# A change to a kernel

A Trainium2 kernel in raw Bass. Each change is traced through the code before it is run; then its result is given, and at the end why.

## The inputs

From the reference program:

~~~python
kernel_name = 'mk_seq_preln_d2_jaxref_r4_ee9c2b'
~~~

The reference program's inputs, by name, type and shape:

~~~text
L0_attn_x: float32 [8, 512, 512]
L0_attn_Wq: float32 [512, 512]
L0_attn_Wk: float32 [512, 512]
L0_attn_Wv: float32 [512, 512]
L0_attn_Wo: float32 [512, 512]
L0_ffn_gate_w: float32 [8, 512]
L0_ffn_w_gate: float32 [8, 256, 512]
L0_ffn_w_up: float32 [8, 256, 512]
L0_ffn_w_down: float32 [8, 512, 256]
L0_ffn_sh_gate: float32 [512, 512]
L0_ffn_sh_up: float32 [512, 512]
L0_ffn_sh_down: float32 [512, 512]
L0_ffn_se_gate_w: float32 [1, 512]
L1_attn_weight_qkv: float32 [1536, 512]
L1_attn_weight_out: float32 [512, 512]
L1_ffn_gate_w: float32 [512, 64]
L1_ffn_bias: float32 [64]
L1_ffn_w_gate: float32 [64, 512, 192]
L1_ffn_w_up: float32 [64, 512, 192]
L1_ffn_w_down: float32 [64, 192, 512]
L1_ffn_ws_gate: float32 [512, 192]
L1_ffn_ws_up: float32 [512, 192]
L1_ffn_ws_down: float32 [192, 512]
~~~

## The kernel

This version passes the check below. Parts that the changes do not touch are left out, as marked.

~~~python
from contextlib import ExitStack
import concourse.bass as bass
from concourse import mybir
F32 = mybir.dt.float32
I32 = mybir.dt.int32
U32 = mybir.dt.uint32
ALU = mybir.AluOpType
ACT = mybir.ActivationFunctionType
AX = mybir.AxisListType
P = 128
C = 512
CC = C // P
TOKENS = 4096
TILES = TOKENS // P
LN_EPS = 1e-5
BATCHES = 8
SEQ = TOKENS // BATCHES
# ... lines 18 to 25 left out
    def __init__(self, eng, sem, base=0):
        self.eng, self.sem, self.base, self.n = eng, sem, base, 0
# ... lines 28 to 32 left out
def constants(nc, ctx, ident, ones):
    set_up = ctx.enter_context(nc.semaphore("constants_set"))
    with nc.Block() as block:
        @block.gpsimd
        def _(pool):
            nc.gpsimd.memset(ident[:], 0.0).then_inc(set_up, 1)
# ... lines 39 to 53 left out
def first_attention(nc, x_dram, wq, wk, wv, wo, X, ident, ones):
    with ExitStack() as ctx:
        sb = lambda name, shape: ctx.enter_context(nc.sbuf_tensor(name, shape, F32))
        sem = lambda name: ctx.enter_context(nc.semaphore(name))
        ps = lambda name, shape: ctx.enter_context(nc.psum_tensor(name, shape, F32))
# ... lines 59 to 63 left out
        eps = sb("a_eps", [P, 1])
        shift = sb("a_shift", [P, 1])
        carrier = sb("a_carrier", [P, 4])
# ... lines 67 to 75 left out
        pj = ps("a_pj", [P, 2, SEQ])
# ... lines 77 to 85 left out
        pj_full = sem("a_pj_full")
        pj_taken = [sem("a_pj_taken0"), sem("a_pj_taken1")]
# ... lines 88 to 108 left out
        def _(pool):
            nc.gpsimd.memset(eps[:], LN_EPS).then_inc(zeroed, 1)
# ... lines 111 to 124 left out
        def _(pe):
            def bank_free(n, b):
                pe.wait_ge(pj_taken[n % 2], b * (T_PER // 2) + ST // 2 + n // 2)
            def transposes(b, first):
                pe.wait_ge(xn_ready, b + 1)
                for c in range(CC):
# ... lines 131 to 133 left out
                    elif c >= 2:
                        pe.wait_ge(pj_taken[c % 2], 1)
                    for i in range(ST):
                        ins = pe.transpose(pj[:, c % 2, P * i:P * (i + 1)], xn[:, i, P * c:P * (c + 1)], ident[:])
                    ins.then_inc(pj_full, 1)
            def project(u, b):
# ... lines 140 to 148 left out
                ins.then_inc(pj_full, 1)
# ... lines 150 to 173 left out
            def outputs(b, u):
                pe.wait_ge(attn_ready, (b + 1) * QUADS)
                for i in range(ST):
# ... lines 177 to 180 left out
                    ins.then_inc(pj_full, 1)
            def batch(b, last):
                for k in range(2):
                    pe.wait_ge(pj_taken[k], b * (T_PER // 2) + 2)
                for u in range(12):
                    project(u, b)
                for k in range(2):
                    pe.wait_ge(pj_taken[k], b * (T_PER // 2) + 8)
# ... lines 189 to 207 left out
        def _(act):
            def root(b):
                act.wait_ge(var_ready, b + 1)
                nc.scalar.activation(std[:], mean_var[:, :, 1], ACT.Sqrt, bias=eps[:]).then_inc(std_ready, 1)
            def take_xnT(b, c, n):
                act.wait_ge(pj_full, n)
                nc.scalar.copy(xnT[:, c, :], pj[:, c % 2, :]).then_inc(pj_taken[c % 2], 1)
            def batch(b, last):
                for u in range(0, 12, 2):
                    kind, j = divmod(u, 4)
                    act.wait_ge(pj_full, b * T_PER + 4 + u + 1)
                    if kind == 0:
                        nc.scalar.mul(qT[:, j, :], pj[:, 0, :], ATTN_SCALE).then_inc(pj_taken[0], 1)
                    elif kind == 1:
                        for r in range(4):
                            ins = nc.scalar.copy(kT[32 * r:32 * r + 32, 4 * j + r, :], pj[32 * r:32 * r + 32, 0, :])
                        ins.then_inc(pj_taken[0], 1)
                    else:
                        nc.scalar.copy(v[:, j, :], pj[:, 0, :]).then_inc(pj_taken[0], 1)
# ... lines 227 to 248 left out
        def _(dve):
# ... lines 250 to 261 left out
            def take_xnT(c, n):
                dve.wait_ge(pj_full, n)
                dve.tensor_copy(xnT[:, c, :], pj[:, 1, :]).then_inc(pj_taken[1], 1)
# ... lines 265 to 274 left out
            def batch(b, last):
                steps = Steps(dve, dve_steps, b * PER_TURN + 2)
                for u in range(1, 12, 2):
                    kind, j = divmod(u, 4)
                    dve.wait_ge(pj_full, b * T_PER + 4 + u + 1)
                    if kind == 0:
                        dve.tensor_scalar(qT[:, j, :], pj[:, 1, :], ATTN_SCALE, None, ALU.mult).then_inc(pj_taken[1], 1)
                    elif kind == 1:
                        for r in range(4):
                            ins = dve.tensor_copy(kT[32 * r:32 * r + 32, 4 * j + r, :], pj[32 * r:32 * r + 32, 1, :])
                        ins.then_inc(pj_taken[1], 1)
                    else:
                        dve.tensor_copy(v[:, j, :], pj[:, 1, :]).then_inc(pj_taken[1], 1)
# ... lines 288 to 294 left out
                for i in range(ST):
                    dve.wait_ge(pj_full, b * T_PER + 4 + (12 if last else 16) + i + 1)
                    xt = X[:, bass.ds(b * ST + i, 1), :].rearrange("p t c -> p (t c)")
                    dve.tensor_tensor(xt, xt, pj[:, i % 2, :], ALU.add).then_inc(pj_taken[i % 2], 1)
# ... lines 299 to 312 left out
GROUP = 4
GROUPS = TILES // GROUP
# ... lines 315 to 318 left out
def tile_row(X, t):
    return X[:, bass.ds(t, 1), :].rearrange("p t c -> p (t c)")
def group_rows(x, g):
    return x.rearrange("(t p) c -> p t c", p=P)[:, GROUP * g:GROUP * (g + 1), :]
def first_ffn_shared(nc, X, ident, ones, before, gate_w, sh_gate, sh_up, sh_down, w_gate, w_up, w13, xs, table,
                     weight_all, slot_all, tile_expert, tile_slot, w_p):
    with ExitStack() as ctx:
        sb = lambda name, shape, dt=F32: ctx.enter_context(nc.sbuf_tensor(name, shape, dt))
        sem = lambda name: ctx.enter_context(nc.semaphore(name))
        ps = lambda name, shape: ctx.enter_context(nc.psum_tensor(name, shape, F32))
        w_g, w_u, w_d = (w_p[:, :, C * j:C * (j + 1)] for j in range(3))
        w_route = sb("b_wroute", [P, CC, E1 + 1])
        eps = sb("b_eps", [P, 1])
        carrier = sb("b_carrier", [P, 8])
        empty = sb("b_empty", [P, SLOTS1 // P], U32)
        zrow = sb("b_zrow", [P, C])
# ... lines 335 to 372 left out
        pj = ps("b_pj", [P, 2, C])
# ... lines 374 to 382 left out
        pj_full = sem("b_pj_full")
        pj_taken = [sem("b_pj_taken0"), sem("b_pj_taken1")]
# ... lines 385 to 399 left out
        def _(sp):
# ... lines 401 to 404 left out
            sp.dma_start(table.rearrange("(p s) one -> p (s one)", p=P), empty[:]).then_inc(rows_zeroed, 16)
            sp.dma_start(xs[TOKENS:ROWS, :], zrow[:]).then_inc(rows_zeroed, 16)
# ... lines 407 to 410 left out
            for g in range(GROUPS):
                sp.wait_ge(xn_ready, g + 1)
                sp.dma_start(group_rows(xs[0:TOKENS, :], g), xn[:]).then_inc(xn_stored, 16)
            sp.wait_ge(xn_stored, 16 * GROUPS)
            sp.wait_ge(rows_zeroed, 32)
        @block.gpsimd
        def _(pool):
            nc.gpsimd.memset(eps[:], LN_EPS).then_inc(set_up, 1)
            nc.gpsimd.memset(total[:], 0.0).then_inc(set_up, 1)
            nc.gpsimd.memset(zrow[:], 0.0).then_inc(set_up, 1)
            nc.gpsimd.iota(empty[:], [[0, SLOTS1 // P]], base=TOKENS, channel_multiplier=0).then_inc(set_up, 1)
# ... lines 422 to 431 left out
            def turn(g):
                pool.wait_ge(slots_ready, g + 1)
                pool.wait_ge(carried, g)
                nc.gpsimd.tensor_tensor(carrier[:, 0:1], eps[:], eps[:], ALU.add).then_inc(carried, 1)
# ... lines 436 to 443 left out
            pool.wait_ge(scattered, 16 * GROUPS * GROUP * TOP1)
        PJ = 8
        @block.tensor
        def _(pe):
            def bank_free(u, g):
                pe.wait_ge(pj_taken[u % 2], g * (PJ // 2) + 2 + u // 2)
            def transposes(g, first):
                pe.wait_ge(xn_ready, g + 1)
                for c in range(CC):
                    if not first:
                        bank_free(c, g - 1)
                    elif c >= 2:
                        pe.wait_ge(pj_taken[c % 2], 1)
                    for i in range(GROUP):
                        ins = pe.transpose(pj[:, c % 2, P * i:P * (i + 1)], xn[:, i, P * c:P * (c + 1)], ident[:])
                    ins.then_inc(pj_full, 1)
            def group(g, last):
                for k in range(2):
                    pe.wait_ge(pj_taken[k], g * (PJ // 2) + 2)
                pe.wait_ge(chosen_ready, g)
                for i in range(GROUP):
                    for c in range(CC):
                        ins = pe.matmul(lg[:, i, :], xnT[:, c, P * i:P * (i + 1)], w_route[:, c, :],
                                        start=(c == 0), stop=(c == CC - 1))
                ins.then_inc(lg_full, 1)
                for f in range(HSC1):
                    pe.wait_ge(h_ready, g * HSC1 + f - 1) if f >= 1 else pe.wait_ge(h_ready, g * HSC1)
                    for k, w in ((0, w_g), (1, w_u)):
                        for c in range(CC):
                            ins = pe.matmul(up[:, 2 * (f % 2) + k, :], w[:, c, P * f:P * (f + 1)], xnT[:, c, :],
                                            start=(c == 0), stop=(c == CC - 1))
                    ins.then_inc(up_full, 1)
                pe.wait_ge(chosen_ready, g + 1)
                pe.wait_ge(slots_ready, g)
                for i in range(GROUP + 1):
                    for j in range(min(i + 1, GROUP)):
                        ins = pe.matmul(cnt[:, i, :], ones[:, P:2 * P] if j == i else ones[:, 0:P], chosen[:, j, :],
                                        start=(j == 0), stop=(j == min(i, GROUP - 1)))
                ins.then_inc(cnt_full, 1)
                if not last:
                    transposes(g + 1, False)
                pe.wait_ge(h_ready, (g + 1) * HSC1)
                for i in range(GROUP):
                    bank_free((0 if last else 4) + i, g)
                    for f in range(HSC1):
                        ins = pe.matmul(pj[:, i % 2, :], hT[:, f, P * i:P * (i + 1)], w_d[:, f, :],
                                        start=(f == 0), stop=(f == HSC1 - 1))
                    ins.then_inc(pj_full, 1)
# ... lines 492 to 498 left out
        def _(act):
            def root(g):
                act.wait_ge(var_ready, g + 1)
                nc.scalar.activation(std[:], mean_var[:, :, 1], ACT.Sqrt, bias=eps[:]).then_inc(std_ready, 1)
            def take_xnT(c, n):
                act.wait_ge(pj_full, n)
                nc.scalar.copy(xnT[:, c, :], pj[:, c % 2, :]).then_inc(pj_taken[c % 2], 1)
            def group(g, last):
                act.wait_ge(gap_ready, g + 1)
                nc.scalar.activation(gates[:], gap[:], ACT.Sigmoid).then_inc(gates_ready, 1)
                if not last:
                    root(g + 1)
                for f in range(HSC1):
                    act.wait_ge(up_full, g * HSC1 + f + 1)
                    act.wait_ge(h_ready, g * HSC1 + f - 1) if f >= 1 else act.wait_ge(h_ready, g * HSC1)
                    nc.scalar.activation(sil[:, f % 2, :], up[:, 2 * (f % 2), :], ACT.Silu).then_inc(sil_ready, 1)
                if not last:
                    for c in (0, 2):
                        take_xnT(c, g * PJ + 4 + c + 1)
# ... lines 518 to 522 left out
            with act.Fori(1, GROUPS - 1) as g:
                group(g, False)
            group(GROUPS - 1, True)
        @block.vector
        def _(dve):
            def normalise(g, steps, first):
                layernorm_tiles(dve, steps, lambda i: tile_row(X, g * GROUP + i), stats, mean_var, GROUP,
                                carrier[:, 4:5], eps[:]).then_inc(var_ready, 1)
# ... lines 531 to 535 left out
                for i in range(GROUP):
                    ins = dve.tensor_scalar(xn[:, i, :], tile_row(X, g * GROUP + i),
                                            mean_var[:, i, 0:1], rstd[:, i:i + 1], ALU.subtract, ALU.mult)
                ins.then_inc(xn_ready, 1)
            def take_xnT(c, n):
                dve.wait_ge(pj_full, n)
                dve.tensor_copy(xnT[:, c, :], pj[:, 1, :]).then_inc(pj_taken[1], 1)
            def choose(g, steps):
# ... lines 544 to 546 left out
                dve.tensor_copy(carrier[:, 5:6], eps[:])
# ... lines 548 to 551 left out
                dve.tensor_copy(carrier[:, 6:7], eps[:])
# ... lines 553 to 567 left out
            def place_slots(g, steps):
                steps.mark(dve.tensor_tensor(base[:], total[:], region[:], ALU.add))
                dve.wait_ge(cnt_full, g + 1)
                steps.wait()
                steps.mark(dve.tensor_tensor(place[:], cnt[:, 0:GROUP, :],
                                             base[:].unsqueeze(1).broadcast_to([P, GROUP, E1]), ALU.add))
                steps.mark(dve.tensor_tensor(total[:], total[:], cnt[:, GROUP, :], ALU.add))
                steps.wait()
                for k in range(TOP1):
                    ins = dve.tensor_tensor(picked[:, :, k, :], onehot[:, :, k, :], place[:], ALU.mult)
                steps.mark(ins)
                steps.wait()
                steps.mark(dve.tensor_reduce(slot_f[:], picked[:], AX.X, ALU.add))
                steps.wait()
                dve.wait_ge(scattered, g * (16 * GROUP * TOP1))
                dve.tensor_copy(token_now[:], token_id[:, bass.ds(g * GROUP, GROUP)])
                dve.tensor_copy(slot_all_f[:, bass.ds(g * GROUP, GROUP), :], slot_f[:])
                dve.tensor_copy(expert_all[:, bass.ds(g * GROUP, GROUP), :], best_f[:])
                dve.tensor_copy(slot_now[:], slot_f[:]).then_inc(slots_ready, 1)
                dve.wait_ge(gates_ready, g + 1)
                steps.mark(dve.tensor_copy(weight_all[:, bass.ds(g * GROUP, GROUP), :], gates[:, :, 0:TOP1]))
            PER_TURN = 13
            def group(g, last):
                steps = Steps(dve, steps_sem, g * PER_TURN + 2)
                choose(g, steps)
                if not last:
                    normalise(g + 1, steps, False)
                for f in range(HSC1):
                    dve.wait_ge(sil_ready, g * HSC1 + f + 1)
                    dve.tensor_tensor(hT[:, f, :], sil[:, f % 2, :], up[:, 2 * (f % 2) + 1, :], ALU.mult)\
                        .then_inc(h_ready, 1)
                place_slots(g, steps)
                assert steps.n == PER_TURN - (2 if last else 0), steps.n
                if not last:
                    for c in (1, 3):
                        take_xnT(c, g * PJ + 4 + c + 1)
                for i in range(GROUP):
                    dve.wait_ge(pj_full, g * PJ + 4 + (0 if last else 4) + i + 1)
                    dve.scalar_tensor_tensor(out=tile_row(X, g * GROUP + i), in0=pj[:, i % 2, :],
                                             scalar=gates[:, i, 2:3], in1=tile_row(X, g * GROUP + i),
                                             op0=ALU.mult, op1=ALU.add).then_inc(pj_taken[i % 2], 1)
                return steps
# ... lines 610 to 613 left out
            group(0, False)
            with dve.Fori(1, GROUPS - 1) as g:
                group(g, False)
            steps = group(GROUPS - 1, True)
# ... lines 618 to 641 left out
            steps.mark(dve.tensor_scalar(past[:], t_expert[:], float(TOKENS // P), None, ALU.mult))
# ... lines 643 to 663 left out
def first_ffn_experts(nc, ident, w13, w13_loaded, w2, w_down, xs, table, ys, tile_expert, tile_slot, w_qkv, w_p,
                      qkv_loaded):
    with ExitStack() as ctx:
        sb = lambda name, shape, dt=F32: ctx.enter_context(nc.sbuf_tensor(name, shape, dt))
        sem = lambda name: ctx.enter_context(nc.semaphore(name))
        ps = lambda name, shape: ctx.enter_context(nc.psum_tensor(name, shape, F32))
        ids = sb("c_ids", [P, 2, 1], U32)
# ... lines 671 to 676 left out
        carrier = sb("c_carrier", [P, 2])
# ... lines 678 to 683 left out
        gathered = [sem("c_gathered0"), sem("c_gathered1")]
# ... lines 685 to 702 left out
                for p in range(2):
                    tile(ii, p, "")
            for p in range(2):
                tile(PAIRS1 - 1, p, "last")
# ... lines 707 to 712 stand in the diff
            sp.dma_start(w_p[:], w_qkv.rearrange("(c p) o -> p c o", p=P)).then_inc(qkv_loaded, 16)
        @block.gpsimd
        def _(pool):
            def load_ids(ii, p, start):
                slot = pool.value_load(tile_slot[0:1, bass.ds(ii * 2 + p, 1)], min_val=0, max_val=SLOTS1 - P)
                if not start:
                    pool.wait_ge(gathered[p], ii * 16)
                pool.dma_start(ids[:, p, :], table[bass.ds(slot, P), :]).then_inc(ids_loaded[p], 16)
            def tile(ii, p, which):
# ... lines 722 to 727 left out
                nc.gpsimd.tensor_tensor(carrier[:, 0:1], ident[:, 0:1], ident[:, 0:1], ALU.add).then_inc(carried, 1)
                nc.gpsimd.indirect_dma_start(xg[:, p, :], None, xs,
                                             bass.IndirectOffsetOnAxis(ap=ids[:, p, :], axis=0)).then_inc(gathered[p], 16)
# ... lines 731 to 733 left out
        def _(pe):
            def turn_x(ii, p, start):
                pe.wait_ge(gathered[p], ii * 16 + 16)
                if not start:
                    pe.wait_ge(xgT_ready, ii * 2 + p - 1)
                for c in range(CC):
                    ins = pe.transpose(xp[:, p, P * c:P * (c + 1)], xg[:, p, P * c:P * (c + 1)], ident[:])
                ins.then_inc(x_turned, 1)
            def load_expert(ii, p):
                return pe.value_load(tile_expert[0:1, bass.ds(ii * 2 + p, 1)], min_val=0, max_val=E1 - 1)
            def turn_h(ii, p, start):
# ... lines 745 to 747 left out
                for f in range(HC1):
                    ins = pe.transpose(hp[:, p, P * f:P * (f + 1)], h[:, p, P * f:P * (f + 1)], ident[:])
                ins.then_inc(h_turned, 1)
            def down(ii, p, start, e):
# ... lines 752 to 754 left out
                for f in range(HC1):
                    ins = pe.matmul(yp[:, p, :], hT[:, p, P * f:P * (f + 1)],
                                    w2[:, bass.ds(e * HC1 + f, 1), :].rearrange("p a c -> p (a c)"),
                                    start=(f == 0), stop=(f == HC1 - 1))
                ins.then_inc(y_full, 1)
            def tile(ii, p, which):
# ... lines 761 to 768 left out
                for c in range(CC):
                    ins = pe.matmul(up[:, p, :], xgT[:, p, P * c:P * (c + 1)],
                                    w13[:, bass.ds(e * CC + c, 1), :].rearrange("p a f -> p (a f)"),
# ... lines 772 to 787 left out
        def _(act):
            def take_x(ii, p, start):
# ... lines 790 to 792 left out
                nc.scalar.copy(xgT[:, p, :], xp[:, p, :]).then_inc(xgT_ready, 1)
            def store(ii, p):
                act.wait_ge(y_ready, ii * 2 + p + 1)
                act.dma_start(ys[bass.ds(ii * (2 * P) + p * P, P), :], y[:, p, :]).then_inc(stored[p], 16)
# ... lines 797 to 843 left out
def second_attention(nc, X, ident, ones, ys, slot_all, weight_all, w_out, w_p, qkv_loaded):
    with ExitStack() as ctx:
        sb = lambda name, shape, dt=F32: ctx.enter_context(nc.sbuf_tensor(name, shape, dt))
        sem = lambda name: ctx.enter_context(nc.semaphore(name))
        ps = lambda name, shape: ctx.enter_context(nc.psum_tensor(name, shape, F32))
        w_o = sb("d_wo", [P, CC, C])
        minus_half = sb("d_minus_half", [P, 1])
        carrier = sb("d_carrier", [P, 4])
# ... lines 852 to 874 left out
        gathered = [sem("d_gathered0"), sem("d_gathered1")]
# ... lines 876 to 902 left out
        def _(pool):
            nc.gpsimd.memset(minus_half[:], -0.5).then_inc(set_up, 1)
            pool.wait_ge(set_up, 1)
            def gather(m, l, slots):
# ... lines 907 to 910 left out
                nc.gpsimd.tensor_tensor(carrier[:, 0:1], minus_half[:], minus_half[:], ALU.add).then_inc(carried, 1)
                for t in range(TOP1):
                    nc.gpsimd.indirect_dma_start(y[:, t, :], None, ys, bass.IndirectOffsetOnAxis(
                        ap=slot_now[:, l, t:t + 1], axis=0)).then_inc(gathered[l % 2], 16)
# ... lines 915 to 977 left out
        def _(act):
            def take_x(n, l):
                act.wait_ge(x_turned, n + 1)
                nc.scalar.copy(xnT[:, l % 2, :], xp[:]).then_inc(xnT_ready, 1)
            def take_qkv(n, l, j, side, start):
# ... lines 983 to 987 left out
                else:
                    nc.scalar.copy(tile_row((k, v)[j - 1], side * POS + l), qkv_p[:, j, :]).then_inc(qkv_ready, 1)
# ... lines 990 to 992 left out
            def take_a(n, l):
                act.wait_ge(a_turned, n + 1)
                nc.scalar.copy(aoT[:, l % 2, :], ap[:]).then_inc(aoT_ready, 1)
# ... lines 996 to 1016 left out
        def _(dve):
            def tile(ch, l):
                return tile_row(X, ch + l // POS + (l % POS) * CHUNKS)
            def carry(column):
                dve.tensor_copy(carrier[:, column:column + 1], minus_half[:])
            def slots(ch, first):
                by_chunk = slot_all[:].rearrange("p (l ch) t -> p l ch t", ch=CHUNKS)
                if not first:
                    for p in range(2):
                        dve.wait_ge(gathered[p], ch * (16 * TOP1 * POS // 2))
                    carry(1)
                dve.tensor_copy(slot_now[:], by_chunk[:, :, bass.ds(ch, 1), :].rearrange("p l c t -> p l (c t)"))\
                    .then_inc(slots_ready, 1)
            def combine(ch, l, steps):
                m = ch * POS + l
                x = tile(ch, l)
                dve.wait_ge(gathered[l % 2], (ch * (POS // 2) + l // 2 + 1) * (16 * TOP1))
                for t in range(TOP1):
                    weight = weight_all[:, bass.ds(ch + l * CHUNKS, 1), t:t + 1].rearrange("p a b -> p (a b)")
# ... lines 1036 to 1062 left out
            def scores(n, l, side, start, steps):
# ... lines 1064 to 1067 left out
                steps.mark(dve.tensor_tensor(prod[:, 0:m, :], k[:, bass.ds(side * POS, m), :],
                                             q[:, l % Q_RING:l % Q_RING + 1, :].broadcast_to([P, m, C]), ALU.mult))
                steps.wait()
                steps.mark(dve.tensor_reduce(s[:, 0:m, :], prod[:, 0:m, :].rearrange("p m (h d) -> p m h d", h=HEADS),
                                             AX.X, ALU.add))
                steps.wait()
                steps.mark(dve.tensor_reduce(most[:], s[:, 0:m, :].rearrange("p m h -> p h m"), AX.X, ALU.max))
# ... lines 1075 to 1077 left out
            def average(n, l, side, steps):
                m = l + 1
                dve.wait_ge(e_ready, n + 1)
                steps.mark(dve.tensor_reduce(most[:], e[:, 0:m, :].rearrange("p m h -> p h m"), AX.X, ALU.add))
# ... lines 1082 to 1088 left out
                vs = v[:, bass.ds(side * POS, m), :].rearrange("p m (h d) -> p m h d", h=HEADS)
# ... lines 1090 to 1092 left out
                dve.tensor_reduce(ao[:, l % Q_RING, :], prod[:, 0:m, :].rearrange("p m c -> p c m"), AX.X, ALU.add)\
# ... lines 1094 to 1132 left out
CAP = 2 * (512 * TOP2 // E2)
SLOTS2 = E2 * CAP
ROWS2 = TOKENS + CAP
XC = C + E2
FAR = 3.0e38
NO_SLOT = 1.0e6
RING = 4
# ... lines 1140 to 1146 stand in the diff
        ps = lambda name, shape: ctx.enter_context(nc.psum_tensor(name, shape, F32))
        w_g = sb("e_wg", [P, CC, H2])
        w_u = sb("e_wu", [P, CC, H2])
        w_d = sb("e_wd", [P, 2, C])
        w_route = sb("e_wroute", [P, CC, E2])
        bias_all = sb("e_bias", [P, E2])
        eps = sb("e_eps", [P, 1])
        carrier = sb("e_carrier", [P, 12])
        empty = sb("e_empty", [E2, CAP], U32)
        zrow = sb("e_zrow", [CAP, XC])
        set_iota = sb("e_set_iota", [P, SETS])
        expert_iota = sb("e_expert_iota", [P, E2])
        region = sb("e_region", [P, E2])
        token_id = sb("e_token_id", [P, TILES])
        stats = sb("e_stats", [P, GROUP, 6])
# ... lines 1162 to 1167 stand in the diff
        hT = sb("e_hT", [P, 2, GROUP * P])
        sil = sb("e_sil", [P, 2, GROUP * P])
        score = sb("e_score", [P, GROUP, E2])
        biased = sb("e_biased", [P, GROUP, E2])
# ... lines 1172 to 1194 left out
        pj = ps("e_pj", [P, 2, C])
# ... lines 1196 to 1199 left out
        rows_set = sem("e_rows_set")
# ... lines 1201 to 1205 left out
        x_final = sem("e_x_final")
        x_stored = sem("e_x_stored")
        pj_full = sem("e_pj_full")
        pj_taken = [sem("e_pj_taken0"), sem("e_pj_taken1")]
        lg_full = sem("e_lg_full")
        score_ready = sem("e_score_ready")
        chosen_ready = sem("e_chosen_ready")
        weight_ready = sem("e_weight_ready")
# ... lines 1214 to 1219 left out
        steps_sem = sem("e_steps")
# ... lines 1221 to 1225 left out
        def _(sp):
            sp.dma_start(w_route[:], gate_w.rearrange("(c p) e -> p c e", p=P)).then_inc(w_loaded, 16)
            sp.dma_start(bias_all[:], bias.unsqueeze(0).broadcast_to([P, E2])).then_inc(w_loaded, 16)
            for dst, src in ((w_g, ws_gate), (w_u, ws_up)):
                sp.dma_start(dst[:], src.rearrange("(c p) o -> p c o", p=P)).then_inc(w_loaded, 16)
            for f in range(2):
                sp.dma_start(w_d[0:HP[f], f, :], ws_down[P * f:P * f + HP[f], :]).then_inc(w_loaded, 16)
# ... lines 1233 to 1239 stand in the diff
                    sp.dma_start(dst, src[e].rearrange("(p c) f -> p c f", c=n)).then_inc(ring_loaded[e], 16)
            for g in range(GROUPS):
                sp.wait_ge(xn_ready, g + 1)
                sp.dma_start(group_rows(xs[0:TOKENS, 0:C], g), xn[:]).then_inc(xn_stored, 16)
# ... lines 1244 to 1255 stand in the diff
                out, pattern, base=base, channel_multiplier=m,
                allow_small_or_imprecise_dtypes=True).then_inc(set_up, 1)
            nc.gpsimd.memset(eps[:], LN_EPS).then_inc(set_up, 1)
            nc.gpsimd.memset(total[:], 0.0).then_inc(set_up, 1)
            nc.gpsimd.memset(zrow[:], 0.0).then_inc(set_up, 1)
            iota(empty[:], [[1, CAP]], TOKENS, 0)
            iota(set_iota[:], [[1, SETS]], 0, 0)
            iota(expert_iota[:], [[1, E2]], 0, 0)
# ... lines 1264 to 1270 stand in the diff
                pool.wait_ge(carried, g)
                nc.gpsimd.tensor_tensor(carrier[:, 0:1], eps[:], eps[:], ALU.add).then_inc(carried, 1)
                for i in range(GROUP):
                    for k in range(TOP2):
                        nc.gpsimd.indirect_dma_start(
                            table, bass.IndirectOffsetOnAxis(ap=slot_now[:, i, k:k + 1], axis=0),
                            token_now[:, i:i + 1], None, bounds_check=SLOTS2 - 1, oob_is_err=False)\
                            .then_inc(scattered, 16)
            turn(0)
            with pool.Fori(1, GROUPS) as g:
                turn(g)
            pool.wait_ge(scattered, 16 * GROUPS * GROUP * TOP2)
        PJ = 8
        @block.tensor
        def _(pe):
            def bank_free(u, g):
                pe.wait_ge(pj_taken[u % 2], g * (PJ // 2) + 2 + u // 2)
            def transposes(g, first):
                pe.wait_ge(xn_ready, g + 1)
                for c in range(CC):
                    if not first:
                        bank_free(c, g - 1)
                    elif c >= 2:
                        pe.wait_ge(pj_taken[c % 2], 1)
                    for i in range(GROUP):
                        ins = pe.transpose(pj[:, c % 2, P * i:P * (i + 1)], xn[:, i, P * c:P * (c + 1)], ident[:])
                    ins.then_inc(pj_full, 1)
            def group(g, last):
                for k in range(2):
                    pe.wait_ge(pj_taken[k], g * (PJ // 2) + 2)
                for i in range(GROUP):
                    for c in range(CC):
                        ins = pe.matmul(lg[:, i, :], xnT[:, c, P * i:P * (i + 1)], w_route[:, c, :],
                                        start=(c == 0), stop=(c == CC - 1))
                ins.then_inc(lg_full, 1)
                for f in range(2):
                    pe.wait_ge(h_ready, g * 2)
                    for k, w in ((0, w_g), (1, w_u)):
                        for c in range(CC):
                            ins = pe.matmul(up[0:HP[f], f, k, :], w[:, c, P * f:P * f + HP[f]], xnT[:, c, :],
                                            start=(c == 0), stop=(c == CC - 1))
                    ins.then_inc(up_full, 1)
                if not last:
                    transposes(g + 1, False)
                pe.wait_ge(h_ready, g * 2 + 2)
                for i in range(GROUP):
                    bank_free((0 if last else 4) + i, g)
                    for f in range(2):
                        ins = pe.matmul(pj[:, i % 2, :], hT[0:HP[f], f, P * i:P * (i + 1)], w_d[0:HP[f], f, :],
                                        start=(f == 0), stop=(f == 1))
                    ins.then_inc(pj_full, 1)
                pe.wait_ge(chosen_ready, g + 1)
                pe.wait_ge(slots_ready, g)
                for i in range(GROUP + 1):
                    for j in range(min(i + 1, GROUP)):
                        ins = pe.matmul(cnt[:, i, :], ones[:, P:2 * P] if j == i else ones[:, 0:P], chosen[:, j, :],
                                        start=(j == 0), stop=(j == min(i, GROUP - 1)))
                ins.then_inc(cnt_full, 1)
            pe.wait_ge(w_loaded, 96)
            transposes(0, True)
            group(0, False)
            with pe.Fori(1, GROUPS - 1) as g:
                group(g, False)
            group(GROUPS - 1, True)
        @block.scalar
        def _(act):
            def root(g):
                act.wait_ge(var_ready, g + 1)
                nc.scalar.activation(std[:], mean_var[:, :, 1], ACT.Sqrt, bias=eps[:]).then_inc(std_ready, 1)
# ... lines 1340 to 1349 stand in the diff
                    nc.scalar.activation(sil[0:HP[f], f, :], up[0:HP[f], f, 0, :], ACT.Silu).then_inc(sil_ready, 1)
# ... lines 1351 to 1364 stand in the diff
            def carry(column):
                dve.tensor_copy(carrier[:, column:column + 1], eps[:])
            def statistics(g, steps):
                layernorm_tiles(dve, steps, lambda i: tile_row(X, g * GROUP + i), stats, mean_var, GROUP,
                                carrier[:, 4:5], eps[:]).then_inc(var_ready, 1)
            def normalise(g, steps, first):
# ... lines 1371 to 1375 left out
                for i in range(GROUP):
                    ins = dve.tensor_scalar(xn[:, i, :], tile_row(X, g * GROUP + i),
                                            mean_var[:, i, 0:1], rstd[:, i:i + 1], ALU.subtract, ALU.mult)
                ins.then_inc(xn_ready, 1)
            def take_xnT(c, n):
                dve.wait_ge(pj_full, n)
                dve.tensor_copy(xnT[:, c, :], pj[:, 1, :]).then_inc(pj_taken[1], 1)
# ... lines 1383 to 1387 left out
            def choose_sets(g, steps):
# ... lines 1389 to 1415 left out
                steps.mark(dve.tensor_reduce(set_kept[:], set_onehot[:].rearrange("p i k s -> p i s k"), AX.X, ALU.add))
# ... lines 1417 to 1424 left out
            def choose(g, steps):
# ... lines 1426 to 1441 left out
                dve.tensor_reduce(chosen[:], onehot[:].rearrange("p i k e -> p i e k"), AX.X, ALU.add)\
# ... lines 1443 to 1446 left out
                steps.mark(dve.tensor_reduce(weight_sum[:], weight[:], AX.X, ALU.add))
# ... lines 1448 to 1451 left out
                dve.scalar_tensor_tensor(out=weight_rows[:], in0=weight[:], scalar=ROUTE_SCALE,
                                         in1=weight_sum[:].unsqueeze(2).broadcast_to(G3), op0=ALU.mult, op1=ALU.mult)\
                    .then_inc(weight_ready, 1)
            def place_slots(g, steps):
                dve.wait_ge(cnt_full, g + 1)
                steps.mark(dve.tensor_tensor(place[:], cnt[:, 0:GROUP, :], total[:].unsqueeze(1).broadcast_to(G3),
                                             ALU.add))
                steps.wait()
                steps.mark(dve.tensor_tensor(total[:], total[:], cnt[:, GROUP, :], ALU.add))
                steps.mark(dve.scalar_tensor_tensor(out=fits[:], in0=place[:], scalar=float(CAP), in1=chosen[:],
                                                    op0=ALU.is_lt, op1=ALU.mult))
                steps.wait()
                steps.mark(dve.tensor_tensor(place[:], place[:], region[:].unsqueeze(1).broadcast_to(G3), ALU.add))
                steps.wait()
                steps.mark(dve.tensor_tensor(place[:], place[:], fits[:], ALU.mult))
                steps.wait()
                carry(10)
                for i in range(GROUP):
                    ins = dve.max(slot_top[:, i, :], place[:, i, :])
                steps.mark(ins)
                steps.wait()
                steps.mark(dve.tensor_scalar(slot_none[:], slot_top[:], 0.0, NO_SLOT, ALU.is_equal, ALU.mult))
                steps.wait()
                steps.mark(dve.scalar_tensor_tensor(out=slot_top[:], in0=slot_top[:], scalar=1.0, in1=slot_none[:],
                                                    op0=ALU.subtract, op1=ALU.add))
                steps.wait()
                dve.wait_ge(scattered, g * (16 * GROUP * TOP2))
                dve.tensor_scalar(token_now[:], token_id[:, bass.ds(g * GROUP, GROUP)], 0.0, None, ALU.add)
                dve.tensor_copy(slot_now[:], slot_top[:]).then_inc(slots_ready, 1)
            PER_TURN = 1 + 1 + 10 + 1 + 7 + 8
            def group(g, last):
                steps = Steps(dve, steps_sem, g * PER_TURN + 2)
                if not last:
                    statistics(g + 1, steps)
                    normalise(g + 1, steps, False)
                choose_sets(g, steps)
                hidden(g)
                if not last:
# ... lines 1490 to 1503 stand in the diff
            steps = Steps(dve, steps_sem)
            statistics(0, steps)
            normalise(0, steps, True)
            for c in (1, 3):
                take_xnT(c, c + 1)
            group(0, False)
# ... lines 1510 to 1517 stand in the diff
        ps = lambda name, shape: ctx.enter_context(nc.psum_tensor(name, shape, F32))
        ids_rows = sb("f_ids_rows", [E2, CAP], U32)
        ids_rows_f = sb("f_ids_rows_f", [E2, CAP])
        ids_f = sb("f_ids_f", [CAP, E2])
        ids = sb("f_ids", [CAP, ROWS_RING, 1], U32)
# ... lines 1523 to 1527 left out
        y = sb("f_y", [CAP, RING, C])
        carrier = sb("f_carrier", [P, 2])
# ... lines 1530 to 1538 left out
        gathered = [sem(f"f_gathered{r}") for r in range(ROWS_RING)]
        added = sem("f_added")
# ... lines 1541 to 1543 left out
        sil_ready = sem("f_sil_ready")
        h_ready = sem("f_h_ready")
        h_turned = sem("f_h_turned")
        hT_ready = sem("f_hT_ready")
# ... lines 1548 to 1554 stand in the diff
                expert(r, r, 0, "first")
            with eng.Fori(1, TURNS - 1) as t:
                for r in range(ROWS_RING):
                    expert(t * ROWS_RING + r, r, t, "")
# ... lines 1559 to 1562 left out
        def _(sp):
            sp.dma_start(ids_rows[:], table.rearrange("(e s) one -> e (s one)", e=E2)).then_inc(ids_loaded, 16)
        @block.gpsimd
        def _(pool):
            def gather(e, r, n):
                pool.wait_ge(ids_ready, e + 1)
                pool.wait_ge(carried, n)
                nc.gpsimd.tensor_tensor(carrier[:, 0:1], ident[:, 0:1], ident[:, 0:1], ALU.add).then_inc(carried, 1)
                nc.gpsimd.indirect_dma_start(xg[:, r, :], None, xs, bass.IndirectOffsetOnAxis(
                    ap=ids[:, r, :], axis=0)).then_inc(gathered[r], 16)
            def add(e, r, n):
                pool.wait_ge(y_ready, e + 1)
# ... lines 1575 to 1582 stand in the diff
                    add(e, r, e * 2 + AHEAD + 1)
                else:
                    add(e, r, E2 + e)
            for e in range(AHEAD):
# ... lines 1587 to 1597 stand in the diff
                pe.wait_ge(gathered[r], t * 16 + 16)
                if not start:
                    pe.wait_ge(xgT_ready, e - 1)
                rows = xg[:, r, 0:C].rearrange("s (p c) -> s c p", c=CC)
                for c in range(CC):
                    ins = pe.transpose(xp[:, r % 2, CAP * c:CAP * (c + 1)], rows[:, c, :], ident[0:CAP, 0:CAP])
                ins.then_inc(x_turned, 1)
            def turn_h(e, r, start):
# ... lines 1606 to 1609 left out
                for f in range(2):
                    ins = pe.transpose(hp[:, r % 2, CAP * f:CAP * (f + 1)], halves[:, f, :], ident[0:CAP, 0:CAP])
                ins.then_inc(h_turned, 1)
            def down(e, r, start):
# ... lines 1614 to 1616 left out
                for f in range(2):
                    ins = pe.matmul(yp[:, r % 2, :], hT[:, r % 2, CAP * f:CAP * (f + 1)], wd_ring[:, r % RING, f, :],
                                    start=(f == 0), stop=(f == 1))
                ins.then_inc(y_full, 1)
            def expert(e, r, t, which):
                first = which == "first" and r == 0
                pe.wait_ge(ring_loaded[r % RING], (t * 2 + r // RING) * 48 + 48)
# ... lines 1624 to 1626 left out
                for k, w in ((0, wg_ring), (1, wu_ring)):
                    for c in range(CC):
                        ins = pe.matmul(up[:, r % 2, H2 * k:H2 * (k + 1)], xgT[:, r % 2, CAP * c:CAP * (c + 1)],
                                        w[:, r % RING, c, :], start=(c == 0), stop=(c == CC - 1))
# ... lines 1631 to 1638 left out
            pe.transpose(hp[:, 0, 0:E2], ids_rows_f[:], ident[0:E2, 0:E2]).then_inc(ids_turned, 1)
# ... lines 1640 to 1644 left out
        def _(act):
            def load(e, r):
                act.wait_ge(y_full, e - (RING - 1))
                for dst, src, n in ((wg_ring[:, r, :, :], w_gate, CC), (wu_ring[:, r, :, :], w_up, CC),
                                    (wd_ring[:, r, :, :], w_down, 2)):
                    act.dma_start(dst, src[bass.ds(e, 1)].rearrange("a (p c) f -> p (a c) f", c=n))\
                        .then_inc(ring_loaded[r], 16)
            def take_x(e, r, start):
# ... lines 1653 to 1655 left out
                nc.scalar.copy(xgT[:, r % 2, :], xp[:, r % 2, 0:CC * CAP]).then_inc(xgT_ready, 1)
            def expert(e, r, t, which):
# ... lines 1658 to 1663 left out
                if not (which == "first" and r < 2) and not (which == "last" and r >= ROWS_RING - RING + 2):
                    load(e + RING - 2, (r - 2) % RING)
# ... lines 1666 to 1668 left out
        def _(dve):
            def pick_ids(e, r, start):
                if not start:
                    dve.wait_ge(added, (e - ROWS_RING + 1) * 16)
                dve.tensor_scalar(ids[:, r, :], ids_f[:, bass.ds(e, 1)], 0.0, None, ALU.add).then_inc(ids_ready, 1)
# ... lines 1674 to 1678 left out
            def take_y(e, r, start):
                dve.wait_ge(y_full, e + 1)
                if not start:
                    dve.wait_ge(added, (e - RING + 1) * 16)
                weight = xg[:, r, bass.ds(e + C, 1)]
                dve.tensor_scalar(y[:, r % RING, :], yp[:, r % 2, :], weight, None, ALU.mult).then_inc(y_ready, 1)
            def expert(e, r, t, which):
# ... lines 1686 to 1693 left out
                if not first:
                    take_y(e - 1, (r - 1) % ROWS_RING, which == "first" and r <= RING)
# ... lines 1696 to 1707 left out
def program(nc, x, wq, wk, wv, wo, route1, w_gate1, w_up1, w_down1, sh_gate, sh_up, sh_down, w_qkv, w_out,
            route2, bias2, w_gate2, w_up2, w_down2, ws_gate, ws_up, ws_down, out):
    rows_1 = nc.dram_tensor("rows_1", [ROWS, C], F32).ap()
    table_1 = nc.dram_tensor("table_1", [SLOTS1, 1], U32).ap()
# ... lines 1712 to 1718 stand in the diff
        constants(nc, ctx, ident, ones)
        with ExitStack() as rows_ctx:
            X = rows_ctx.enter_context(nc.sbuf_tensor("X", [P, TILES, C], F32))
            first_attention(nc, x, wq, wk, wv, wo, X, ident, ones)
            with ExitStack() as routed:
# ... lines 1724 to 1728 left out
                with ExitStack() as weights:
# ... lines 1730 to 1734 left out
                    first_ffn_shared(nc, X, ident, ones, w13_loaded, route1, sh_gate, sh_up, sh_down, w_gate1, w_up1,
                                     w13, rows_1, table_1, weight_all, slot_all, tile_expert, tile_slot, w_p)
                    w2 = sb("w2", [P, HC1 * E1, C])
                    first_ffn_experts(nc, ident, w13, w13_loaded, w2, w_down1, rows_1, table_1, expert_rows,
                                      tile_expert, tile_slot, w_qkv, w_p, qkv_loaded)
                second_attention(nc, X, ident, ones, expert_rows, slot_all, weight_all, w_out, w_p, qkv_loaded)
            wg_ring = rows_ctx.enter_context(nc.sbuf_tensor("wg_ring", [P, RING, CC, H2], F32))
            wu_ring = rows_ctx.enter_context(nc.sbuf_tensor("wu_ring", [P, RING, CC, H2], F32))
# ... lines 1743 to 1751 stand in the diff
    from concourse import mybir as _mybir
    from concourse.bass_utils import run_bass_kernel_spmd as _run
    a = {name: _np.asarray(value) for name, value in inputs.items()}
    turned = lambda w: _np.swapaxes(w, -1, -2)
    laid_out = {
        "x": a["L0_attn_x"].reshape(TOKENS, C),
        "wq": turned(a["L0_attn_Wq"]), "wk": turned(a["L0_attn_Wk"]), "wv": turned(a["L0_attn_Wv"]),
        "wo": turned(a["L0_attn_Wo"]),
        "route1": turned(_np.concatenate([a["L0_ffn_gate_w"], a["L0_ffn_se_gate_w"]], axis=0)),
# ... lines 1761 to 1770 left out
    for name, value in laid_out.items():
        value = _np.ascontiguousarray(value)
        arrays[f"in_{name}_dram"] = value
        args.append(nc.dram_tensor(f"in_{name}_dram", value.shape, _mybir.dt.from_np(value.dtype),
                                   kind="ExternalInput").ap())
    out = nc.dram_tensor("out_dram", (TOKENS, C), F32, kind="ExternalOutput").ap()
# ... lines 1777 to 1779 left out
~~~

## The check

Each version is built for the chip and then run in the instruction-level simulator with its race detector on. The run must end, and the outputs must be finite and agree with the reference within bounds. A version can fail by a data race, a semaphore race, a deadlock, NaN or inf, wrong values, a read of memory that it has not written, or a refusal by the build. The simulator fills memory that was never written with NaN and refuses most reads of bytes that still belong to an earlier tile.

## Change 1, to the kernel above

~~~diff
--- before.py
+++ after.py
@@ -707,6 +707,8 @@
         block = ctx.enter_context(nc.Block())
         @block.sync
         def _(sp):
+            for p in range(2):
+                sp.wait_ge(gathered[p], 16)
             for e in range(E1):
                 sp.dma_start(w2[:, HC1 * e:HC1 * (e + 1), :],
                              w_down[e].rearrange("(c p) o -> p c o", p=P)).then_inc(w2_loaded, 16)
@@ -1140,7 +1142,7 @@
 ROWS_RING = 2 * RING
 AHEAD = 4
 def second_ffn_shared(nc, X, ident, ones, gate_w, bias, ws_gate, ws_up, ws_down, w_gate, w_up, w_down,
-                      wg_ring, wu_ring, wd_ring, ring_loaded, xs, table, total_rows):
+                      wg_ring, wu_ring, wd_ring, ring_loaded, xs, table, out):
     with ExitStack() as ctx:
         sb = lambda name, shape, dt=F32: ctx.enter_context(nc.sbuf_tensor(name, shape, dt))
         sem = lambda name: ctx.enter_context(nc.semaphore(name))
@@ -1162,6 +1164,7 @@
         mean_var = sb("e_mean_var", [P, GROUP, 2])
         std = sb("e_std", [P, GROUP])
         rstd = sb("e_rstd", [P, GROUP])
+        y = sb("e_y", [P, GROUP, C])
         xn = sb("e_xn", [P, GROUP, C])
         weight_rows = sb("e_weight_rows", [P, GROUP, E2])
         xnT = sb("e_xnT", [P, CC, GROUP * P])
@@ -1233,7 +1236,6 @@
             sp.wait_ge(set_up, SET_UP)
             sp.dma_start(table.rearrange("(e s) one -> e (s one)", e=E2), empty[:]).then_inc(rows_set, 16)
             sp.dma_start(xs[TOKENS:ROWS2, :], zrow[:]).then_inc(rows_set, 16)
-            sp.dma_start(total_rows[TOKENS:ROWS2, :], zrow[:, 0:C]).then_inc(rows_set, 16)
             for e in range(RING):
                 for dst, src, n in ((wg_ring[:, e, :, :], w_gate, CC), (wu_ring[:, e, :, :], w_up, CC),
                                     (wd_ring[:, e, :, :], w_down, 2)):
@@ -1244,12 +1246,12 @@
                 sp.wait_ge(weight_ready, g + 1)
                 sp.dma_start(group_rows(xs[0:TOKENS, C:XC], g), weight_rows[:]).then_inc(weight_stored, 16)
                 sp.wait_ge(x_final, g + 1)
-                sp.dma_start(group_rows(total_rows[0:TOKENS, :], g), X[:, GROUP * g:GROUP * (g + 1), :])\
+                sp.dma_start(group_rows(out, g), X[:, GROUP * g:GROUP * (g + 1), :])\
                     .then_inc(x_stored, 16)
             sp.wait_ge(xn_stored, 16 * GROUPS)
             sp.wait_ge(weight_stored, 16 * GROUPS)
             sp.wait_ge(x_stored, 16 * GROUPS)
-            sp.wait_ge(rows_set, 48)
+            sp.wait_ge(rows_set, 32)
         @block.gpsimd
         def _(pool):
             iota = lambda out, pattern, base, m: nc.gpsimd.iota(
@@ -1264,7 +1266,7 @@
             iota(region[:], [[CAP, E2]], 1, 0)
             iota(token_id[:], [[P, TILES]], 0, 1)
             nc.gpsimd.memset(carrier[:], 0.0).then_inc(set_up, 1)
-            pool.wait_ge(rows_set, 48)
+            pool.wait_ge(rows_set, 32)
             pool.wait_ge(set_up, SET_UP)
             def turn(g):
                 pool.wait_ge(slots_ready, g + 1)
@@ -1340,10 +1342,12 @@
             def take_xnT(c, n):
                 act.wait_ge(pj_full, n)
                 nc.scalar.copy(xnT[:, c, :], pj[:, c % 2, :]).then_inc(pj_taken[c % 2], 1)
-            def group(g, last):
+            def group(g, start, last):
                 if not last:
                     root(g + 1)
                 act.wait_ge(lg_full, g + 1)
+                if not start:
+                    act.wait_ge(weight_ready, g)
                 nc.scalar.activation(score[:], lg[:], ACT.Sigmoid).then_inc(score_ready, 1)
                 for f in range(2):
                     act.wait_ge(up_full, g * 2 + f + 1)
@@ -1351,14 +1355,19 @@
                 if not last:
                     for c in (0, 2):
                         take_xnT(c, g * PJ + 4 + c + 1)
+                if not start:
+                    act.wait_ge(x_final, g)
+                for i in range(GROUP):
+                    act.wait_ge(pj_full, g * PJ + 4 + (0 if last else 4) + i + 1)
+                    nc.scalar.copy(y[:, i, :], pj[:, i % 2, :]).then_inc(pj_taken[i % 2], 1)
             act.wait_ge(set_up, SET_UP)
             root(0)
             for c in (0, 2):
                 take_xnT(c, c + 1)
-            group(0, False)
+            group(0, True, False)
             with act.Fori(1, GROUPS - 1) as g:
-                group(g, False)
-            group(GROUPS - 1, True)
+                group(g, False, False)
+            group(GROUPS - 1, False, True)
         @block.vector
         def _(dve):
             G3 = [P, GROUP, E2]
@@ -1490,14 +1499,11 @@
                     for c in (1, 3):
                         take_xnT(c, g * PJ + 4 + c + 1)
                 choose(g, steps)
-                for i in range(GROUP):
-                    dve.wait_ge(pj_full, g * PJ + 4 + (0 if last else 4) + i + 1)
-                    x = tile_row(X, g * GROUP + i)
-                    dve.tensor_tensor(x, x, pj[:, i % 2, :], ALU.add).then_inc(pj_taken[i % 2], 1)
+                place_slots(g, steps)
                 for k in range(2):
                     dve.wait_ge(pj_taken[k], g * (PJ // 2) + (4 if last else 6))
-                dve.tensor_copy(carrier[:, 3:4], eps[:]).then_inc(x_final, 1)
-                place_slots(g, steps)
+                x = X[:, bass.ds(g * GROUP, GROUP), :]
+                dve.tensor_tensor(x, x, y[:], ALU.add).then_inc(x_final, 1)
                 assert steps.n == PER_TURN - (2 if last else 0), steps.n
             dve.wait_ge(set_up, SET_UP)
             dve.wait_ge(w_loaded, 96)
@@ -1510,8 +1516,7 @@
             with dve.Fori(1, GROUPS - 1) as g:
                 group(g, False)
             group(GROUPS - 1, True)
-def second_ffn_experts(nc, ident, w_gate, w_up, w_down, wg_ring, wu_ring, wd_ring, ring_loaded, xs, table, total_rows,
-                       out):
+def second_ffn_experts(nc, ident, w_gate, w_up, w_down, wg_ring, wu_ring, wd_ring, ring_loaded, xs, table, out):
     with ExitStack() as ctx:
         sb = lambda name, shape, dt=F32: ctx.enter_context(nc.sbuf_tensor(name, shape, dt))
         sem = lambda name: ctx.enter_context(nc.semaphore(name))
@@ -1548,7 +1553,6 @@
         y_full = sem("f_y_full")
         y_ready = sem("f_y_ready")
         carried = sem("f_carried")
-        copied = sem("f_copied")
         TURNS = E2 // ROWS_RING
         def turns(eng, expert):
             for r in range(ROWS_RING):
@@ -1575,8 +1579,9 @@
                 pool.wait_ge(added, e * 16)
                 pool.wait_ge(carried, n)
                 nc.gpsimd.tensor_tensor(carrier[:, 0:1], ident[:, 0:1], ident[:, 0:1], ALU.add).then_inc(carried, 1)
-                nc.gpsimd.indirect_dma_start(total_rows, bass.IndirectOffsetOnAxis(ap=ids[:, r, :], axis=0),
-                                             y[:, r % RING, :], None, compute_op=ALU.add).then_inc(added, 16)
+                nc.gpsimd.indirect_dma_start(out, bass.IndirectOffsetOnAxis(ap=ids[:, r, :], axis=0),
+                                             y[:, r % RING, :], None, bounds_check=TOKENS - 1, oob_is_err=False,
+                                             compute_op=ALU.add).then_inc(added, 16)
             def expert(e, r, t, which):
                 if not (which == "last" and r >= ROWS_RING - AHEAD):
                     gather(e + AHEAD, (r + AHEAD) % ROWS_RING, e * 2 + AHEAD)
@@ -1587,11 +1592,6 @@
                 gather(e, e, e)
             turns(pool, expert)
             pool.wait_ge(added, 16 * E2)
-            rows = TOKENS // 8
-            for b in range(8):
-                pool.dma_start(out[rows * b:rows * (b + 1), :], total_rows[rows * b:rows * (b + 1), :])\
-                    .then_inc(copied, 16)
-            pool.wait_ge(copied, 16 * 8)
         @block.tensor
         def _(pe):
             def turn_x(e, r, t, start):
@@ -1712,7 +1712,6 @@
     expert_rows = nc.dram_tensor("expert_rows", [2 * PAIRS1 * P, C], F32).ap()
     rows_2 = nc.dram_tensor("rows_2", [ROWS2, XC], F32).ap()
     table_2 = nc.dram_tensor("table_2", [SLOTS2, 1], U32).ap()
-    total_rows = nc.dram_tensor("total_rows", [ROWS2, C], F32).ap()
     with ExitStack() as ctx:
         ident = ctx.enter_context(nc.sbuf_tensor("ident", [P, P], F32))
         ones = ctx.enter_context(nc.sbuf_tensor("ones", [P, 2 * P], F32))
@@ -1743,9 +1742,9 @@
             wd_ring = rows_ctx.enter_context(nc.sbuf_tensor("wd_ring", [HH2, RING, 2, C], F32))
             ring_loaded = [rows_ctx.enter_context(nc.semaphore(f"ring_loaded{r}")) for r in range(RING)]
             second_ffn_shared(nc, X, ident, ones, route2, bias2, ws_gate, ws_up, ws_down, w_gate2, w_up2, w_down2,
-                              wg_ring, wu_ring, wd_ring, ring_loaded, rows_2, table_2, total_rows)
+                              wg_ring, wu_ring, wd_ring, ring_loaded, rows_2, table_2, out)
             second_ffn_experts(nc, ident, w_gate2, w_up2, w_down2, wg_ring, wu_ring, wd_ring, ring_loaded, rows_2,
-                               table_2, total_rows, out)
+                               table_2, out)
 def kernel(**inputs):
     import numpy as _np
     import concourse.bacc as _bacc
~~~

### Trace

1. The diff, hunk by hunk.
 - `first_ffn_experts`: SP waits `gathered[p]` >= 16, p = 0 and 1, before the `w2` loads.
 - `second_ffn_shared`: parameter `total_rows` becomes `out`.
 - New SBUF tensor `e_y` [128, 4, 512].
 - The zero-row DMA into `total_rows` goes, and `rows_set` is awaited at 32 in two places.
 - SP stores final X rows into `out`.
 - ACT `group` waits `weight_ready` before the sigmoid and `x_final` before new copies `pj` -> `y`, which increment `pj_taken`.
 - DVE drops its four `pj` adds, runs `place_slots` first, waits `pj_taken`, then does one add X += y with `x_final`.
 - `second_ffn_experts`: the accumulating scatter goes to `out` with a bounds check; the final copies and `copied` go. Signatures and calls follow.

2. SP wait on `gathered`. Could the first gathers depend on `w2`? In the printed lines a gather needs its ids and the `carried` step. `load_ids` with start skips its wait. PE reads `w2` only in `down`, after gathers. Lines 722 to 727 are left out; nothing printed closes a cycle. Could two gathers fill the count together? The next gather on slot p is preceded by `pool.wait_ge(gathered[p], ii * 16)` in `load_ids`, so at ii = 1 the first has all 16. The count 16 therefore means the first gather.

3. `rows_set`. The DMAs left are the table and `xs[TOKENS:ROWS2]`: 2 × 16 = 32. Both waits ask for the full count.

4. Space. `e_y` takes 4·512·4 = 8 KiB per partition. X holds 64 KiB, `xn` and `xnT` 8 each, `hT` and `sil` 4 each. The `up` slices to `2 * H2` in one PSUM bank bound H2 by 256, so the two gate rings are at most 16 KiB each and `wd_ring` is 16 KiB; the shared weights are at most 12 KiB. That is about 156 KiB plus small tensors, well below about 208 KiB.

5. `pj_taken` counts. The prologue gives 2 per bank. A middle group gives 2 from `take_xnT` and 2 from outputs. After group 0 each bank is at 6; DVE waits g·4+6 = 6. After group 3: 2+16 = 18 = 12+6. Group 7 has no next transposes: 30+2 = 32, and DVE waits 28+4 = 32. All agree.

6. Can two engines meet one wait on `pj_taken[1]`? It is now incremented by DVE (c = 1, 3) and ACT (i = 1, 3). In group 0 PE transposes c = 1 at count 2, c = 3 after count 3, output i = 1 after `bank_free(5, 0)` = 4, output i = 3 after 5. Each increment needs a `pj_full` that PE issues only after the previous increment. The sequence is serial, so no different increment can satisfy a wait.

7. ACT waits for outputs. With g = 0: `pj_full` 4+4+i+1 = 9..12; the prologue gives 4, transposes(1) 5..8, outputs 9..12. With g = 7: 56+4+0+1 = 61, and the count before it is 4+7·8 = 60. Right. ACT reading PSUM and writing fp32 SBUF is legal.

8. Buffer `y`. ACT writes all four rows before DVE reads: DVE waits both banks' full counts, covering i = 0..3. Rewriting in group g follows `act.wait_ge(x_final, g)`, and DVE's add of group g-1 carries increment number g. Group 0 has no previous reader. Read and write are ordered both ways.

9. What did the removed DVE adds order? PE starts group g after `pj_taken` >= 4g+2, which formerly implied that DVE had finished `choose(g-1)`. Now ACT supplies that count, so `score` could be overwritten early. The new `act.wait_ge(weight_ready, g)` closes it: weight number g is issued after `choose(g-1)` has turned `score` into `weight` and reduced it. Lines 1443 to 1446, where the multiplication stands, are left out, but `weight_ready` is on the derived rows.

10. PSUM `lg`. Is PE's rewrite in group g after ACT's sigmoid g-1? Outputs of g-1 need `h_ready` 2g, which needs `hidden(g-1)`; ACT also issues the sigmoid before the silu that feeds it, and the Trainium skill calls ScalarE a strict FIFO. `choose_sets`, which consumes the score, stands before `hidden` too. Ordered.

11. Others. `hT` rewritten by `hidden(g+1)`: DVE has waited all outputs of g through `pj_taken`, and `cnt_full` comes after them. `up` is held by `h_ready`, g·2. `sil` follows `up_full`, hence the previous `h_ready`. `xn` is held by transposes that DVE observes at c = 3. `cnt` is held by `slots_ready`, g. `chosen` is rewritten only after `cnt_full`.

12. Moved `place_slots`: does it read `chosen` unordered? It waits `cnt_full` g+1, and PE counted after `chosen_ready` g+1. `total` was written in the previous turn under a marked step. `steps.n` does not change because the moved and removed operations were not marked apart from `place_slots` itself. The column-3 carrier copy only carried `x_final`; the real add now carries it and fires at its completion.

13. Deadlock. DVE in group g waits `cnt_full`; PE issues it after outputs; outputs need ACT copies; ACT needs `x_final` g from the previous DVE group. ACT's `root(g+1)` needs `var_ready` from the start of DVE group g. SP's iteration waits `x_final` g+1, while DVE's group g can need at most stores of iteration g-1 for `weight_rows` and of xn number g, stored before that wait. No cycle, at g = 0, middle or 7.

14. `out` as accumulation target. All 4096 rows are stored by 8 DMAs, and SP waits `x_stored` 128 before the block ends. Each scatter waits `added` e·16, so read-modify-writes are serial, as the Trainium skill on DMA requires. Empty slots carry TOKENS+j from `iota`; 4096 and above exceed the bound 4095 and are dropped with `oob_is_err=False`. The table scatter already uses this form with its inclusive limit. Real ids are distinct within one expert. Dropped rows were scratch rows before.

15. Removed final copies. `pool.wait_ge(added, 16 * E2)` remains as the last wait, so `out` is complete. No printed line still names `total_rows` or `copied`.

16. Weighing. The riskiest new access is ACT's overwrite of `score`, closed by the `weight_ready` wait; next is the reuse of `y`, closed by `x_final`. The bounds-checked accumulate is the remaining uncertainty, together with unseen lines. No fault is found, and the forecast is a pass.

Verdict before the run: it passes the check (chance of passing: 87 in 100).

### Result

The version passed the check.

## Why change 1 passed

A near version failed with a data race:

~~~text
RaceCondition: Single-core race (core 0)
WRITE(e_score) without proper synchronization with prior op READ(e_score) which is DVE instruction #2352, but this WRITE is only synchronized with DVE instructions through #2351.
Prior Instruction I-9039 : DVE TensorTensor wait:S[e_chosen_ready]>=R[DVE_tmp_8850] out=[dt.float32@e_weight_set:[[256, 128], [1, 256]]] in=[dt.float32@e_chosen_set:[[256, 128], [1, 256]], dt.float32@e_score_set:[[256, 128], [1, 256]]] op=AluOpType.mult  update:S[e_steps]++1
[cut]
~~~

From that version to this one:

~~~diff
--- before.py
+++ after.py
@@ -1347,4 +1347,6 @@
                     root(g + 1)
                 act.wait_ge(lg_full, g + 1)
+                if not start:
+                    act.wait_ge(weight_ready, g)
                 nc.scalar.activation(score[:], lg[:], ACT.Sigmoid).then_inc(score_ready, 1)
                 for f in range(2):
~~~

The change hands the last `pj_taken` increments of a group from DVE to ACT. When DVE did the adds after `choose(g, steps)`, the PE wait `pe.wait_ge(pj_taken[k], g * (PJ // 2) + 2)` also showed that DVE had finished with the previous scores. With ACT copying `pj` into `y`, PE can compute new logits and raise `lg_full` while DVE is still in `choose`. ACT could then run the next sigmoid into `score`.

The line that keeps this right is `act.wait_ge(weight_ready, g)`. At group g it asks for g increments, so `choose(g-1)` has produced its weights, and those come after the last read of `score`. In group 0 nothing earlier reads it, so `if not start` skips the wait.

The near version differs only by lacking these two lines. Its message names exactly this pair: a WRITE of `e_score` against I-9039, a DVE multiply of `e_chosen_set` and `e_score_set` into `e_weight_set`. The write was synchronized with DVE only through #2351, and the read is #2352. The printed part of the message does not show the writer, but the only write into `score` in the printed code is the sigmoid, and the wait placed directly before it removed the fault. The rule comes from the message: a write must be ordered after the earlier read on another engine.

The trace in hindsight. The forecast was right. Step 9 decided it: it asked what the removed DVE adds had ordered and closed `score` with `weight_ready`. Recounting gives 6, 18 and 32 for `pj_taken` after groups 0, 3 and 7, 9 to 12 and then 61 for `pj_full`, and 156 KiB for the listed buffers. Step 2 rested on left-out pool lines and step 9 on the left-out multiply; I-9039 now confirms that the multiply reads `score` and feeds `weight`. The pass settles, for the simulator, the doubts about a cycle through `gathered` and about the bounds-checked accumulate into `out`. The chip was not run.

To carry over. When PSUM evacuation moves from one engine to another, list every buffer whose reuse was ordered only through the old engine's increments, and find the wait that now covers the old engine's last read of each. Here that buffer was `score`, not the PSUM bank being evacuated.
